# A change to a kernel

A Trainium2 kernel in raw Bass for eight cores. Each change is traced through the code before it is run; then its result is given, and at the end why.

## The inputs

The reference program's inputs, by name, type and shape, before any split over the cores:

~~~text
x: float32 [64, 128, 128]
adj: float32 [128, 128]
L0_gnn_Wg0: float32 [128, 128]
L0_gnn_bg0: float32 [128]
L0_gnn_Wg1: float32 [128, 128]
L0_gnn_bg1: float32 [128]
L0_gnn_Wih: float32 [4, 512, 128]
L0_gnn_Whh: float32 [4, 512, 128]
L0_gnn_bih: float32 [4, 512]
L0_gnn_bhh: float32 [4, 512]
L1_gnn_W1: float32 [128, 128]
L1_gnn_b1: float32 [128]
L1_gnn_W2: float32 [128, 128]
L1_gnn_b2: float32 [128]
L2_gnn_W: float32 [3, 128, 128]
L2_gnn_bias: float32 [128]
L3_gnn_Wqkv: float32 [128, 384]
L3_gnn_Wo: float32 [128, 128]
~~~

## The kernel

This version passes the check below. Parts that the changes do not touch are left out, as marked.

~~~python
from contextlib import ExitStack
import concourse.bass as bass
from concourse import mybir
F32 = mybir.dt.float32
ALU = mybir.AluOpType
ACT = mybir.ActivationFunctionType
AX = mybir.AxisListType
CORES = 8
N = 128
GB = 4
LANES = 2
GW = GB * N
SKIPS = 4
PTS = 8
H = N // 2
# ... lines 16 to 22 stand in the diff
SPLIT = 1e-10
ZERO = 1e-8
LEAST = 1e-17
NONE = 1e-31
# ... lines 27 to 29 left out
CLUSTER = 0.25
GUARD = 1e-24
CLIP = 1e15
REC_MAX = 1e7
CUT = N // 8
EPS_LAPACK = 2.0 ** -24
# ... lines 36 to 38 left out
def build(nc, x, adj, Wg0, bg0, Wg1, bg1, Wih, Whh, bih, bhh, W1, b1, W2, b2, W3, b3, Wqkv, Wo, out):
# ... lines 40 to 42 left out
    with ExitStack() as ctx:
        sbuf = lambda name, shape: ctx.enter_context(nc.sbuf_tensor(name, shape, F32))
        sem = lambda name: ctx.enter_context(nc.semaphore(name))
        bank = [ctx.enter_context(nc.psum_tensor(f"bank{i}", [128, 512], F32)) for i in range(8)]
        ident, ones, below, beside = (sbuf(n, [N, N]) for n in ("ident", "ones", "below", "beside"))
        iota_f, from_end = sbuf("iota_f", [N, N]), sbuf("from_end", [N, N])
        half_ident, off_diag = sbuf("half_ident", [N, N]), sbuf("off_diag", [N, N])
        iota_p = sbuf("iota_p", [N, 1])
        nhalf = sbuf("nhalf", [N, GB])
# ... lines 52 to 57 stand in the diff
        inv_gam, gam_rep = sbuf("inv_gam", [N, N]), sbuf("gam_rep", [N, N])
        prod, upd = sbuf("prod", [N, 3]), sbuf("upd", [N, 2])
        hc = sbuf("hc", [N, 16])
# ... lines 61 to 65 left out
        D_rep, E_rep, NE2 = sbuf("D_rep", [N, N]), sbuf("E_rep", [N, N]), sbuf("NE2", [N, N])
# ... lines 67 to 84 left out
        gam, onehot, dxs = sbuf("gam", [N, N]), sbuf("onehot", [N, N]), sbuf("dxs", [N, N])
        zdn, zup, zt = sbuf("zdn", [N, N]), sbuf("zup", [N, N]), sbuf("zt", [N, N])
        AU, E, rec = sbuf("AU", [N, N]), sbuf("E", [N, N]), sbuf("rec", [N, N])
        es, sg = sbuf("es", [N, 64]), sbuf("sg", [N, 64])
        VT, U, UT = sbuf("VT", [N, N]), sbuf("U", [N, N]), sbuf("UT", [N, N])
# ... lines 90 to 102 left out
        cell, hprev, tanhc = ([sbuf(f"{n}{L}", [N, GW]) for L in range(LANES)] for n in ("cell", "hprev", "tanhc"))
        gates = [sbuf(f"gates{L}", [N, 4, GW]) for L in range(LANES)]
        aggA = [sbuf(f"aggA{L}", [N, GW]) for L in range(LANES)]
        linA, lin1A, xs, HS, X1, P0, P1, P2, X3, XB, X2 = (
# ... lines 107 to 110 left out
        spare = gate_tiles + wnat_tiles
        matrices = wnat[:, :, :].rearrange("p a b -> p (a b)")
        G = matrices[:, 0:H // 2 * 8 * PTS].rearrange("p (j r c d f) -> p j r c d f", r=2, c=2, d=2, f=PTS)
# ... lines 114 to 117 left out
        shift = [sbuf(f"shift{L}", [N, GB]) for L in range(LANES)]
        stats = [sbuf(f"stats{L}", [N, GB, 6]) for L in range(LANES)]
        mv, ve, rstd = ([[sbuf(f"{n}{i}{L}", [N, GB] + w) for L in range(LANES)] for i in range(4)]
                        for n, w in (("mv", [2]), ("ve", []), ("rstd", [])))
        smax, ssum, srec = ([sbuf(f"{n}{L}", [N, GB]) for L in range(LANES)] for n in ("smax", "ssum", "srec"))
        ld_first, ld_adj, ld_w, ld_lstm = sem("ld_first"), sem("ld_adj"), sem("ld_w"), sem("ld_lstm")
        ld_x = [sem("ld_x0"), sem("ld_x1")]
        consts_set, const_ready = sem("consts_set"), sem("const_ready")
        e_vec, e_ten, e_pool = sem("e_vec"), sem("e_ten"), sem("e_pool")
        rows_done, rows_read = sem("rows_done"), sem("rows_read")
        wt_done, wt_read = sem("wt_done"), sem("wt_read")
        setup_done, setup_read = sem("setup_done"), sem("setup_read")
        (x_ready, w_ready, tail_and_sum_set, sumsq_done, norm_done, y_done, hh_own) = (sem(n) for n in
            ("x_ready", "w_ready", "tail_and_sum_set", "sumsq_done", "norm_done", "y_done", "hh_own"))
        upd_ready, B_updated = sem("upd_ready"), sem("B_updated")
        prod_set, beta_set, gamma_set = sem("prod_set"), sem("beta_set"), sem("gamma_set")
        q_final, qt_done, qt_read = sem("q_final"), sem("qt_done"), sem("qt_read")
        NA = ("agg", "lin", "lin1", "mix")
        pA, rA = {n: sem("pA_" + n) for n in NA}, {n: sem("rA_" + n) for n in NA}
        gate_done, gate_read, tanh_done = sem("gate_done"), sem("gate_read"), sem("tanh_done")
        c_mul, c_done, h_done = sem("c_mul"), sem("c_done"), sem("h_done")
        z2_done, root_done = sem("z2_done"), sem("root_done")
        twist_chain, sweep_chain, narrow = sem("twist_chain"), sem("sweep_chain"), sem("narrow")
        levels_set, levels_spread = sem("levels_set"), sem("levels_spread")
        cmp_ready, cmp_summed, cmp_read = sem("cmp_ready"), sem("cmp_summed"), sem("cmp_read")
        lam_in, lam_out, vec_signed, vt_ready, eig_done = (sem(n) for n in
# ... lines 144 to 149 stand in the diff
        hid_copied, bias2_added, bias3_added, sm_in, sm_max, sm_exp, sm_rec = (sem(n) for n in
            ("hid_copied", "bias2_added", "bias3_added", "sm_in", "sm_max", "sm_exp", "sm_rec"))
        LN = [{n: sem(f"ln{i}_{n}") for n in ("in", "stat", "aggr", "ve", "rstd", "shift", "out")} for i in range(4)]
        first_out, out_stored = sem("first_out"), sem("out_stored")
        FUNC = {0: ACT.Sigmoid, 1: ACT.Sigmoid, 2: ACT.Tanh, 3: ACT.Sigmoid}
        ORDER = {3: (0, 2, 3), 4: (0, 2, 1, 3)}
        lanes = range(LANES)
        FIRST, SECOND = range(GB // 2), range(GB // 2, GB)
        bank_conv = lambda L, k: bank[(0, 1, 3, 6)[2 * L + k]]
        bank_y = (bank[4], bank[5])
        bank1 = lambda L, k: bank[2 * L + k]
        bank2 = lambda L, k: bank[4 + 2 * L + k]
        by_graph = lambda a: a.rearrange("p (b n) -> p b n", n=N)
# ... lines 163 to 165 left out
        for name in NA:
            for L in lanes:
# ... lines 168 to 172 left out
        assert max(weight_at) < NSTEP
        stages, gates_before = [], 0
        for p in range(1, SKIPS + 1):
            for s in range(p):
# ... lines 177 to 183 stand in the diff
        block = ctx.enter_context(nc.Block())
        x_g = x.rearrange("b t d -> t b d")
        out_g = out.rearrange("b t d -> t b d")
        @block.sync
        def _(sp):
            sp.dma_start(adj_sb[:, :], adj).then_inc(ld_adj, 16)
            for dst, src in ((Wg0_sb, Wg0), (Wg1_sb, Wg1), (bg0_row, bg0.unsqueeze(0)), (bg1_row, bg1.unsqueeze(0))):
                sp.dma_start(dst[:, :], src).then_inc(ld_first, 16)
            for L in lanes:
                sp.dma_start(xs[L], x_g[:, L * GB:(L + 1) * GB, :]).then_inc(ld_x[L], 16)
# ... lines 194 to 197 left out
            for dst, src in ((W1_sb, W1), (W2_sb, W2), (Wo_sb, Wo)):
                sp.dma_start(dst[:, :], src).then_inc(ld_w, 16)
# ... lines 200 to 202 left out
            sp.dma_start(b2_rep[:, :], b2.unsqueeze(0).broadcast_to([N, N])).then_inc(ld_w, 16)
            sp.dma_start(b3_rep[:, :], b3.unsqueeze(0).broadcast_to([N, N])).then_inc(ld_w, 16)
            for L in lanes:
                for done, graphs in ((first_out, FIRST), (LN[3]["out"], SECOND))[::1 if L == 0 else -1]:
                    sp.wait_ge(done, L + 1)
                    sp.dma_start(out_g[:, L * GB + graphs[0]:L * GB + graphs[-1] + 1, :],
                                 OUTB[L][:, graphs[0]:graphs[-1] + 1, :]).then_inc(out_stored, 16)
            sp.wait_ge(out_stored, 16 * 2 * LANES)
        @block.scalar
        def _(act):
            act.wait_ge(rows_done, 1)
            act.activation(rows_row[:, :], bank[6][0:1, 0:N], ACT.Copy).then_inc(rows_read, 1)
            def take_up(name, L):
                k, func = {"agg": (0, ACT.Copy), "lin": (1, ACT.Relu), "lin1": (0, ACT.Copy), "mix": (1, ACT.Relu)}[name]
                src = bank_conv(L, k)[:, :]
                dst = {"agg": aggA[L][:, :], "lin": linA[L], "lin1": lin1A[L], "mix": hid[:, L * GW:(L + 1) * GW]}[name]
# ... lines 219 to 254 left out
            act.activation(QT[:, :], bank[7][:, N:2 * N], ACT.Copy).then_inc(qt_read, 1)
            act.wait_ge(levels_set, 1)
            act.activation(G[:, PAIRS:H // 2, 0, 0, :, :], spread_n(slice(PAIRS, H // 2)), ACT.Copy).then_inc(levels_spread, 1)
            def tanh(q, p, w, L):
                act.wait_ge(c_done, LANES * q + L + 1)
                act.activation(tanhc[L][:, 0:w], cell[L][:, 0:w], ACT.Tanh).then_inc(tanh_done, 1)
            for q, (p, s, nw, ng, n0) in enumerate(stages):
                w = GB * nw
                for L in lanes:
                    if q > 0:
                        act.wait_ge(h_done, LANES * (q - 1) + L + 1)
                    for k, gate in enumerate(ORDER[ng]):
                        act.wait_ge(gate_done, n0 + L * ng + k + 1)
                        act.activation(gates[L][:, k, 0:w], bank[4 * L + k][:, 0:w], FUNC[gate],
                                       bias=b_col[:, 4 * (p - 1) + gate:4 * (p - 1) + gate + 1]).then_inc(gate_read, 1)
                    if L > 0:
                        tanh(q, p, w, L - 1)
                tanh(q, p, w, LANES - 1)
# ... lines 273 to 278 stand in the diff
            def exponentials(L):
                for b in range(GB):
                    if b in (FIRST[0], SECOND[0]):
                        act.wait_ge(sm_max, 2 * L + b // len(FIRST) + 1)
                    ins = act.activation(SC[L][:, b, :], SC[L][:, b, :], ACT.Exp, bias=smax[L][:, b:b + 1],
                                         accum_out=ssum[L][:, b:b + 1])
                ins.then_inc(sm_exp, 1)
            for L in lanes:
                evac(bank1, "agg", P0, 1, L)
            for L in lanes:
# ... lines 289 to 304 left out
            for L in lanes:
                act.wait_ge(LN[3]["shift"], L + 1)
                for b in FIRST:
                    ins = act.activation(OUTB[L][:, b, :], X2[L][:, b, :], ACT.Identity, bias=shift[L][:, b:b + 1],
                                         scale=rstd[3][L][:, b:b + 1])
                ins.then_inc(first_out, 1)
        @block.gpsimd
        def _(pool):
# ... lines 313 to 337 left out
            pool.tensor_tensor(adj3T[:, 0:N], adjT[:, :], ident[:, :], ALU.mult).then_inc(e_pool, 1)
            pool.tensor_tensor(adj3T[:, N:2 * N], adjT[:, :], below[:, :], ALU.mult).then_inc(e_pool, 1)
            pool.wait_ge(e_pool, 3)
            pool.tensor_tensor(adj3T[:, 2 * N:3 * N], adjT[:, :], adj3T[:, 0:N], ALU.subtract).then_inc(e_pool, 1)
            pool.wait_ge(e_pool, 4)
            pool.tensor_tensor(adj3T[:, 2 * N:3 * N], adj3T[:, 2 * N:3 * N], adj3T[:, N:2 * N], ALU.subtract)\
                .then_inc(e_pool, 1)
            pool.affine_select(out=mask[:, :], in_=adj_sb[:, :], compare_op=ALU.is_ge, fill=NEG, base=0,
                               pattern=[[-1, N]], channel_multiplier=1).then_inc(e_pool, 1)
# ... lines 347 to 378 stand in the diff
            pool.wait_ge(z2_done, 1)
            pool.tensor_tensor(es[:, 11:12], es[:, 10:11], nhalf[:, 0:1], ALU.pow).then_inc(root_done, 1)
            for L in lanes:
                root(0, L)
            pool.wait_ge(eig_done, 2)
            for L in lanes:
                pool.wait_ge(pB["agg"], L + 1)
                pool.tensor_tensor(X1[L], X1[L], U_b2[:, :].unsqueeze(1).broadcast_to([N, GB, N]), ALU.add)\
                    .then_inc(bias2_added, 1)
            for L in lanes:
                root(1, L)
            for L in lanes:
                pool.wait_ge(LN[1]["out"], L + 1)
# ... lines 392 to 397 left out
        def _(pe):
            pe.wait_ge(const_ready, 6)
            pe.wait_ge(ld_adj, 16)
            pe.transpose(bank[0][:, 0:N], adj_sb[:, :], ident[:, :]).then_inc(e_ten, 1)
            pe.wait_ge(e_vec, 9)
            pe.matmul(bank[1][:, 0:N], ones[:, :], deg_row[:, :], start=True, stop=True).then_inc(e_ten, 1)
# ... lines 404 to 410 left out
            def convolutions():
                bk = bank_conv
                cols = lambda b: slice(b * N, (b + 1) * N)
                for L in lanes:
                    pe.wait_ge(ld_x[L], 16)
                    for b in range(GB):
                        mm = pe.matmul(bk(L, 0)[:, cols(b)], xs[L][:, b, :], adjT[:, :], start=True, stop=True)
# ... lines 418 to 493 left out
            for q, (p, s, nw, ng, n0) in enumerate(stages):
                w = GB * nw
                if q == CMP_BEFORE:
                    pe.wait_ge(cmp_ready, 1)
                    pe.matmul(bank[3][:, 0:N], ones[:, :], gam[:, :], start=True, stop=True).then_inc(cmp_summed, 1)
# ... lines 499 to 503 left out
                for L in lanes:
                    if s == 0 and q > 0:
                        pe.wait_ge(h_done, LANES * (q - 1) + L + 1)
                    if q > 0:
                        pe.wait_ge(gate_read, stages[q - 1][4] + (L + 1) * stages[q - 1][3])
                    out_k = [bank[4 * L + k][:, 0:w] for k in range(ng)]
                    for k, gate in enumerate(ORDER[ng]):
                        mm = pe.matmul(out_k[k].rearrange("p (b w) -> p b w", w=nw), WihT[:, 4 * (p - 1) + gate, :],
                                       windows(p, L, s), start=True, stop=s == 0)
                        if s == 0:
                            mm.then_inc(gate_done, 1)
                    if s > 0:
                        pe.wait_ge(h_done, LANES * (q - 1) + L + 1)
                        for k, gate in enumerate(ORDER[ng]):
                            pe.matmul(out_k[k], WhhT[:, 4 * (p - 1) + gate, :], hprev[L][:, 0:w],
                                      start=False, stop=True).then_inc(gate_done, 1)
            pe.wait_ge(gate_read, gates_before)
# ... lines 521 to 531 stand in the diff
            pe.matmul(bank[7][:, 0:N], ones[:, :], deg_row[:, :], start=True, stop=True).then_inc(lam_out, 1)
            pe.wait_ge(vt_ready, 1)
# ... lines 534 to 550 stand in the diff
            pe.wait_ge(e_pool, 6)
            def each(banks, name, k, L, lhsT, rhs, waits):
                for s in waits:
                    pe.wait_ge(s, L + 1)
                for b in range(GB):
                    o = banks(L, k)[:, b * N:(b + 1) * N]
                    if rhs is None:
                        mm = pe.transpose(o, lhsT[L][:, b, :], ident[:, :])
                    else:
                        mm = pe.matmul(o, lhsT[L][:, b, :], rhs(b), start=True, stop=True)
                mm.then_inc(pB[name], 1)
            def whole(banks, name, k, L, lhsT, src, waits):
                for s in waits:
                    pe.wait_ge(s, L + 1)
                pe.matmul(banks(L, k)[:, :], lhsT, flat(src[L]), start=True, stop=True).then_inc(pB[name], 1)
# ... lines 566 to 569 left out
            def mix_split(L):
                for k in range(3):
                    pe.wait_ge(rB[f"split{k}"], L + 1)
                for b in range(GB):
                    for k, Y in enumerate((Y0, Y1, Y2)):
                        mm = pe.matmul(bank2(L, 1)[:, b * N:(b + 1) * N], Y[L][:, b, :], W3_sb[:, k, :],
# ... lines 576 to 618 left out
        def _(v):
# ... lines 620 to 741 left out
            v.sem_inc(qt_read, 1)
# ... lines 743 to 753 left out
            v.tensor_scalar(E_rep[:, :], E_rep[:, :], by_width, WIDTH, ALU.mult, ALU.mult)
            v.tensor_scalar(level_D[:, 0, :], D_rep[:, :], by_width, WIDTH, ALU.mult, ALU.mult)
            step(v.tensor_scalar(es[:, 0:1], es[:, 0:1], -1e-5, by_width, ALU.add, ALU.mult))
            v.tensor_tensor(NE2[:, :], E_rep[:, :], E_rep[:, :], ALU.mult)
            v.tensor_scalar(level_D[:, 1, :], D_rep[:, ::-1], by_width, WIDTH, ALU.mult, ALU.mult)
            step(v.tensor_scalar(es[:, 0:1], es[:, 0:1], WIDTH, -FIRST_STEP, ALU.mult, ALU.add))
            v.tensor_scalar(level_n[:, 0, 1:N], NE2[:, 0:N - 1], E2_MIN, -1.0, ALU.max, ALU.mult)
            v.tensor_scalar(level_n[:, 1, :], NE2[:, ::-1], E2_MIN, -1.0, ALU.max, ALU.mult).then_inc(levels_set, 1)
# ... lines 762 to 767 stand in the diff
                def __call__(self, ins):
                    self.c += 1
                    ins.then_inc(self.sem, 1)
                    v.wait_ge(self.sem, self.c)
                def mark(self, ins):
                    self.c += 1
                    ins.then_inc(self.sem, 1)
                    return self.c
                def need(self, mark):
# ... lines 777 to 783 stand in the diff
                    seg = slice(PAIRS * s_, PAIRS * (s_ + 1))
                    wide = lambda a: a[:, seg, :].unsqueeze(3).broadcast_to([N, PAIRS, 2, PTS])
                    shift_all = shifts[:, :].unsqueeze(1).unsqueeze(1).broadcast_to([N, PAIRS, 2, PTS])
                    odd = odd_diff[s_ % 2][:, :, :, :]
                    if i == 0:
                        ins = v.tensor_tensor(G[:, seg, 0, 1, :, :], wide(even_D), shift_all, ALU.subtract)
                    elif i == 1:
                        ins = v.tensor_tensor(odd, wide(odd_D), shift_all, ALU.subtract)
                    elif i == 2:
                        link.need(marks[s_, 1])
                        ins = v.tensor_tensor(G[:, seg, 1, 1, :, :], odd, G[:, seg, 0, 1, :, :], ALU.mult)
                    elif i == 3:
                        ins = v.tensor_tensor(G[:, seg, 1, 0, :, :], odd, wide(even_n), ALU.mult)
                    else:
                        link.need(marks[s_, 2])
                        ins = v.tensor_tensor(G[:, seg, 1, 1, :, :], G[:, seg, 1, 1, :, :], wide(odd_n), ALU.add)
# ... lines 800 to 808 left out
                for s_ in range(SEGS):
# ... lines 810 to 821 left out
                    def between(slot):
# ... lines 823 to 827 left out
                        elif slot < 4:
                            build(s_ + 1, slot)
                        elif slot == PAIRS:
                            marks["mags"] = link.mark(v.scalar_tensor_tensor(
                                mags[:, :, :], P[:, PAIRS:PAIRS + 2, :], -1.0, P[:, PAIRS:PAIRS + 2, :], ALU.mult, ALU.max))
                        elif slot == PAIRS + 1:
                            link.need(marks["mags"])
                            marks["mag"] = link.mark(v.scalar_tensor_tensor(
                                mags[:, 0, :], mags[:, 0, :], TINY, mags[:, 1, :], ALU.max, ALU.max))
                        elif slot == PAIRS + 2:
                            link.need(marks["mag"])
# ... lines 839 to 844 stand in the diff
                        at_terms = link.mark(v.tensor_tensor(
                            terms[:, :, :, :], G[:, PAIRS * s_ + i, :, :, :, :].rearrange("p r c d f -> p r c (d f)"),
                            P[:, 2 * i:2 * i + 2, :].unsqueeze(1).broadcast_to([N, 2, 2, 2 * PTS]), ALU.mult))
# ... lines 848 to 854 left out
                last = polys[:, H // SEG - 1, :, :]
# ... lines 856 to 861 left out
                link.mark(v.tensor_scalar(mags[:, 1, 0:PTS], mags[:, 1, 0:PTS], 0.0, 0.5, ALU.is_ge, ALU.subtract))
                link(v.scalar_tensor_tensor(mags[:, 0, 0:PTS], mags[:, 0, PTS:2 * PTS], level_n[:, 0, H:H + 1], mags[:, 0, 0:PTS],
# ... lines 864 to 866 left out
                    at_counts = link.mark(v.tensor_scalar(cmpb[:, :, f], cmpb[:, :, f], 0.0, None, ALU.is_lt, ALU.add,
                                                          accum_out=cnt[:, f:f + 1]))
                link.need(at_counts)
# ... lines 870 to 881 stand in the diff
                                 accum_out=es[:, 4:5]))
# ... lines 883 to 897 stand in the diff
            pairs_D = G2[:, :, 0, 1, :]
            v.tensor_scalar(pairs_D, even_D, es[:, 5:6], None, ALU.subtract)
            v.tensor_copy(G2[:, :, 0, 0, :], even_n)
            v.tensor_scalar(dxs[:, :], level_D[:, 0, :], es[:, 5:6], None, ALU.subtract)
            odd = zt[:, :].rearrange("p (j d) -> p j d", d=2)
            link(v.tensor_scalar(odd, odd_D, es[:, 5:6], None, ALU.subtract))
# ... lines 904 to 913 left out
            for r in range(2):
                v.tensor_copy(quads(r), by_half(first[:, :, r, :, :]))
                for k in range(2):
                    ins = v.tensor_tensor(part[k][:, :, r, :, :], second[:, :, r, k, :].unsqueeze(2).broadcast_to([N, N // 4, 2, 2]),
                                          first[:, :, k, :, :], ALU.mult)
            link(ins)
            for r in range(2):
                ins = v.tensor_tensor(quads(2 + r), by_half(part[0][:, :, r, :, :]), by_half(part[1][:, :, r, :, :]), ALU.add)
            link(ins)
            for r in range(4):
                for k in range(2):
                    ins = v.tensor_tensor(part8[k][:, :, r, :, :],
# ... lines 926 to 997 left out
            at_least = link.mark(v.tensor_reduce(es[:, 8:9], zt[:, :], AX.X, ALU.min))
# ... lines 999 to 1010 left out
            at_ends = link.mark(v.tensor_copy(zup[:, N - 1:N], onehot[:, N - 1:N]))
            v.scalar_tensor_tensor(from_end[:, :], gam[:, :], 1.0, onehot[:, :], ALU.mult, ALU.mult, accum_out=es[:, 12:13])
            link.need(at_ends)
            link(v.tensor_tensor(zdn[:, :], zdn[:, :], onehot[:, :], ALU.subtract))
            link(v.tensor_tensor(zt[:, :], zdn[:, :], zup[:, :], ALU.add))
            v.scalar_tensor_tensor(gam[:, :], zt[:, :], 1.0, zt[:, :], ALU.mult, ALU.mult,
                                   accum_out=es[:, 10:11]).then_inc(z2_done, 1)
            def norm_stats(i, src, L, graphs=range(GB)):
                v.wait_ge(LN[i]["in"], L + 1)
                for b in graphs:
# ... lines 1021 to 1026 stand in the diff
                    ins = v.bn_aggr(mv[i][L][:, b, :], stats[L][:, b, :])
                ins.then_inc(LN[i]["aggr"], 1)
            def norm_eps(i, L):
                v.wait_ge(LN[i]["aggr"], L + 1)
                v.tensor_scalar(ve[i][L][:, :], mv[i][L][:, :, 1], LN_EPS, None, ALU.add).then_inc(LN[i]["ve"], 1)
            def norm_scale(i, src, dst, L, graphs=range(GB)):
                v.wait_ge(LN[i]["rstd"], L + 1)
                for b in graphs:
                    ins = v.tensor_scalar(dst[L][:, b, :], src[L][:, b, :], mv[i][L][:, b, 0:1],
# ... lines 1036 to 1162 stand in the diff
            link(v.tensor_reduce(es[:, 59:60], U[:, :], AX.X, ALU.add))
            v.tensor_scalar(U_b2[:, :], b2_rep[:, :], es[:, 59:60], None, ALU.mult).then_inc(eig_done, 1)
            def add_up(name, i, banks, k, src, dst, bias, L):
                v.wait_ge(pB[name], L + 1)
                v.wait_ge(bias, L + 1)
                v.tensor_tensor(dst[L], by_graph(banks(L, k)[:, :]), src[L], ALU.add).then_inc(LN[i]["in"], 1)
                norm_stats(i, dst, L)
            def spread(i, L):
                norm_aggr(i, L)
# ... lines 1172 to 1182 left out
            for L in lanes:
                if L > 0:
                    for name, dst, k in (("qk", XM, 1), ("val", VV, 0)):
                        v.wait_ge(pB[name], L + 1)
                        v.tensor_copy(dst[L], by_graph(bank2(L, k)[:, :])).then_inc(rB[name], 1)
                v.wait_ge(pB["score"], L + 1)
# ... lines 1189 to 1230 left out
    graphs = inputs["x"].shape[0] // CORES
# ... lines 1232 to 1243 left out
~~~

## The check

Each version is built for the chip and then run in the instruction-level simulator with its race detector on. The run must end, and the outputs must be finite and agree with the reference within bounds. A version can fail by a data race, a semaphore race, a deadlock, NaN or inf, wrong values, a read of memory that it has not written, or a refusal by the build. The simulator fills memory that was never written with NaN and refuses most reads of bytes that still belong to an earlier tile.

## Change 1, to the kernel above

~~~diff
--- before.py
+++ after.py
@@ -16,7 +16,6 @@
 SEG = 16
 BLOCK = 8
 REFINE = 2
-SWEEPS = 2
 LN_EPS = 1e-5
 NEG = -1e30
 TINY = 1e-30
@@ -52,6 +51,7 @@
         adj_sb, adjT = sbuf("adj_sb", [N, N]), sbuf("adjT", [N, N])
         adj3T = sbuf("adj3T", [N, 3 * N])
         mask = sbuf("mask", [N, N])
+        chosen = ctx.enter_context(nc.sbuf_tensor("chosen", [N, 8], mybir.dt.uint32))
         lap, deg_row, hs = sbuf("lap", [N, N]), sbuf("deg_row", [N, N]), sbuf("hs", [N, 8])
         BQ = sbuf("BQ", [N, 2, N])
         xrow = [sbuf(f"xrow{i}", [N, N]) for i in range(2)]
@@ -144,6 +144,8 @@
             ("lam_in", "lam_out", "vec_signed", "vt_ready", "eig_done"))
         vec_ready, rf_in, rf_AU, rf_S, rf_C, rf_UE, rf_EU, rf_chain = (sem(n) for n in
             ("vec_ready", "rf_in", "rf_AU", "rf_S", "rf_C", "rf_UE", "rf_EU", "rf_chain"))
+        rf_gamma, basis_done, basis_copied, basis_squared = (sem(n) for n in
+            ("rf_gamma", "basis_done", "basis_copied", "basis_squared"))
         NB = ("back", "agg", "lin", "lout", "spec", "split0", "split1", "split2", "mixs", "xT", "qk", "val", "score",
               "attT", "att")
         pB, rB = {n: sem("pB_" + n) for n in NB}, {n: sem("rB_" + n) for n in NB}
@@ -177,7 +179,7 @@
                 ng = 3 if s == 0 else 4
                 stages.append((p, s, N // p, ng, gates_before))
                 gates_before += ng * LANES
-        CMP_BEFORE = 1
+        CMP_BEFORE = 4
         def windows(p, L, s):
             v4 = hid[:, :].rearrange("p (b t) -> p b t", t=N)[:, L * GB:(L + 1) * GB, 0:N // p * p]
             return v4.rearrange("p b (w q) -> p b w q", q=p)[:, :, :, s]
@@ -273,6 +275,18 @@
             for L in lanes:
                 act.wait_ge(h_done, LANES * (len(stages) - 1) + L + 1)
                 act.activation(HS[L], by_graph(hid[:, L * GW:(L + 1) * GW]), ACT.Copy).then_inc(hid_copied, 1)
+            def first_norm(L):
+                act.wait_ge(LN[0]["shift"], L + 1)
+                for b in range(GB):
+                    ins = act.activation(X1[L][:, b, :], bank1(L, 0)[:, b * N:(b + 1) * N], ACT.Identity,
+                                         bias=shift[L][:, b:b + 1], scale=rstd[0][L][:, b:b + 1])
+                ins.then_inc(LN[0]["out"], 1)
+            first_norm(0)
+            act.wait_ge(basis_done, 1)
+            act.activation(zt[:, :], bank[1][:, 0:N], ACT.Copy).then_inc(basis_copied, 1)
+            act.wait_ge(basis_copied, 1)
+            act.activation(onehot[:, :], zt[:, :], ACT.Square).then_inc(basis_squared, 1)
+            first_norm(1)
             def evac(src_bank, name, dst, k, L, func=ACT.Copy, **kw):
                 act.wait_ge(pB[name], L + 1)
                 act.activation(dst[L], by_graph(src_bank(L, k)[:, :]), func, **kw).then_inc(rB[name], 1)
@@ -347,32 +361,6 @@
             for k in range(NSTEP):
                 pool.wait_ge(sumsq_done, k + 1)
                 pool.tensor_tensor(norm2[:, :], sumsq4[:, :], half_col[:, :], ALU.pow).then_inc(norm_done, 1)
-            muls = 0
-            def hidden(q, p, s, nw, ng, L):
-                pool.wait_ge(tanh_done, LANES * q + L + 1)
-                o, tc = gates[L][:, ng - 1, 0:GB * nw], tanhc[L][:, 0:GB * nw]
-                if s < p - 1:
-                    dst = hprev[L][:, 0:GB * nw]
-                else:
-                    dst = windows(p, L, s)
-                    o, tc = (a.rearrange("p (b w) -> p b w", w=nw) for a in (o, tc))
-                pool.tensor_tensor(dst, o, tc, ALU.mult).then_inc(h_done, 1)
-            for q, (p, s, nw, ng, n0) in enumerate(stages):
-                for L in lanes:
-                    c = cell[L][:, 0:GB * nw]
-                    gi, gg, gf = (gates[L][:, k, 0:GB * nw] for k in range(3))
-                    pool.wait_ge(gate_read, n0 + L * ng + (2 if s == 0 else 3))
-                    if s == 0:
-                        pool.tensor_tensor(c, gi, gg, ALU.mult).then_inc(c_done, 1)
-                    else:
-                        pool.tensor_tensor(gi, gi, gg, ALU.mult).then_inc(c_mul, 1)
-                        pool.tensor_tensor(c, gf, c, ALU.mult).then_inc(c_mul, 1)
-                        muls += 2
-                        pool.wait_ge(c_mul, muls)
-                        pool.tensor_tensor(c, c, gi, ALU.add).then_inc(c_done, 1)
-                    if L > 0:
-                        hidden(q, p, s, nw, ng, L - 1)
-                hidden(q, p, s, nw, ng, LANES - 1)
             def root(i, L):
                 pool.wait_ge(LN[i]["ve"], L + 1)
                 pool.tensor_tensor(rstd[i][L][:, :], ve[i][L][:, :], nhalf[:, 0:GB], ALU.pow).then_inc(LN[i]["rstd"], 1)
@@ -521,11 +509,13 @@
             for L in lanes:
                 pe.wait_ge(hid_copied, L + 1)
                 for b in range(GB):
-                    mm = pe.transpose(bank1(L, 0)[:, b * N:(b + 1) * N], HS[L][:, b, :], ident[:, :])
+                    o = bank1(L, 0)[:, b * N:(b + 1) * N]
+                    pe.matmul(o, HS[L][:, b, :], ident[:, :], start=True, stop=False)
+                    mm = pe.matmul(o, ident[:, :], xs[L][:, b, :], start=False, stop=True)
                 mm.then_inc(pB["back"], 1)
-            def keep_clock(times):
+            def keep_clock(times, spare=1):
                 for _ in range(times):
-                    pe.matmul(bank[1][:, 0:N], ident[:, :], ident[:, :], start=True, stop=True)
+                    pe.matmul(bank[spare][:, 0:N], ident[:, :], ident[:, :], start=True, stop=True)
             pe.wait_ge(vec_ready, 1)
             pe.transpose(bank[3][:, 0:N], zt[:, :], ident[:, :]).then_inc(e_ten, 1)
             pe.wait_ge(lam_in, 1)
@@ -534,17 +524,23 @@
             pe.matmul(bank[4][:, 0:N], QT[:, :], VT[:, :], start=True, stop=True).then_inc(e_ten, 1)
             pe.matmul(bank[5][:, 0:N], VT[:, :], QT[:, :], start=True, stop=True).then_inc(e_ten, 1)
             for r in range(REFINE):
+                last = r == REFINE - 1
                 pe.wait_ge(rf_in, 3 * r + 1)
                 pe.matmul(bank[4][:, 0:N], lap[:, :], U[:, :], start=True, stop=True).then_inc(rf_AU, 1)
                 pe.matmul(bank[3][:, 0:N], U[:, :], U[:, :], start=True, stop=True).then_inc(rf_S, 1)
+                if last:
+                    pe.matmul(bank[1][:, 0:N], U[:, :], BQ[:, 1, :], start=True, stop=True).then_inc(basis_done, 1)
                 pe.wait_ge(rf_in, 3 * r + 2)
                 pe.matmul(bank[5][:, 0:N], U[:, :], AU[:, :], start=True, stop=True).then_inc(rf_C, 1)
+                pe.wait_ge(rf_gamma, r + 1)
+                if not last:
+                    pe.matmul(bank[4][:, 0:N], UT[:, :], gam[:, :], start=True, stop=False)
+                pe.matmul(bank[6][:, 0:N], gam[:, :], UT[:, :], start=True, stop=False)
                 pe.wait_ge(rf_in, 3 * r + 3)
-                pe.matmul(bank[4][:, 0:N], UT[:, :], E[:, :], start=True, stop=True).then_inc(rf_UE, 1)
-                pe.matmul(bank[6][:, 0:N], E[:, :], UT[:, :], start=True, stop=True).then_inc(rf_EU, 1)
-            pe.wait_ge(rf_in, 3 * REFINE + 1)
-            pe.matmul(bank[3][:, 0:N], U[:, :], BQ[:, 1, :], start=True, stop=True).then_inc(e_ten, 1)
-            keep_clock(10)
+                if not last:
+                    pe.matmul(bank[4][:, 0:N], UT[:, :], E[:, :], start=False, stop=True).then_inc(rf_UE, 1)
+                pe.matmul(bank[6][:, 0:N], E[:, :], UT[:, :], start=False, stop=True).then_inc(rf_EU, 1)
+            keep_clock(4, 3)
             pe.wait_ge(vec_signed, 1)
             pe.transpose(bank[4][:, 0:N], UT[:, :], ident[:, :]).then_inc(e_ten, 1)
             pe.wait_ge(eig_done, 1)
@@ -762,6 +758,38 @@
             v.memset(es[:, 2:3], FIRST_STEP)
             step(v.tensor_scalar(es[:, 3:4], iota_p[:, :], WIDTH / N, es[:, 0:1], ALU.mult, ALU.add))
             step(v.tensor_scalar(shifts[:, :], steps_f[:, :], FIRST_STEP, es[:, 3:4], ALU.mult, ALU.add))
+            def recurrence():
+                muls = 0
+                for q, (p, s, nw, ng, n0) in enumerate(stages):
+                    w = GB * nw
+                    for L in lanes:
+                        c = cell[L][:, 0:w]
+                        gi, gg, gf = (gates[L][:, k, 0:w] for k in range(3))
+                        v.wait_ge(gate_read, n0 + L * ng + 2)
+                        if s == 0:
+                            v.tensor_tensor(c, gi, gg, ALU.mult).then_inc(c_done, 1)
+                            yield
+                            continue
+                        v.tensor_tensor(gi, gi, gg, ALU.mult).then_inc(c_mul, 1)
+                        yield
+                        v.wait_ge(gate_read, n0 + L * ng + 3)
+                        v.tensor_tensor(c, gf, c, ALU.mult).then_inc(c_mul, 1)
+                        yield
+                        muls += 2
+                        v.wait_ge(c_mul, muls)
+                        v.tensor_tensor(c, c, gi, ALU.add).then_inc(c_done, 1)
+                        yield
+                    for L in lanes:
+                        o, tc = gates[L][:, ng - 1, 0:w], tanhc[L][:, 0:w]
+                        if s < p - 1:
+                            dst = hprev[L][:, 0:w]
+                        else:
+                            dst = windows(p, L, s)
+                            o, tc = (a.rearrange("p (b w) -> p b w", w=nw) for a in (o, tc))
+                        v.wait_ge(tanh_done, LANES * q + L + 1)
+                        v.tensor_tensor(dst, o, tc, ALU.mult).then_inc(h_done, 1)
+                        yield
+            lstm = recurrence()
             class Link:
                 def __init__(self, sem):
                     self.sem, self.c = sem, 0
@@ -777,7 +805,7 @@
                     v.wait_ge(self.sem, mark)
                 def end(self):
                     v.sem_clear(range(self.sem.num, self.sem.num + 1))
-            def sweep():
+            def sweep(lstm_slots):
                 link = Link(sweep_chain)
                 marks = {}
                 def build(s_, i):
@@ -839,6 +867,8 @@
                             marks["scale"] = link.mark(v.reciprocal(scl[:, :], mags[:, 0, :]))
                         elif slot == SEG - 1:
                             build(s_ + 1, 4)
+                        if slot in lstm_slots[s_]:
+                            next(lstm)
                     for i in range(PAIRS):
                         if i > 0:
                             link.need(marks["state"])
@@ -870,12 +900,16 @@
                 return link
             v.wait_ge(wt_done, 8)
             step(v.tensor_copy(G[:, 0:PAIRS, 0, 0, :, :], spread_n(slice(0, PAIRS))))
-            link = sweep()
+            link = sweep(((12,), (4, 5, 11), (4, 5, 11, 12), (7, 8, 9, 10, 11, 12, 13, 14)))
             link.end()
             v.tensor_scalar(gam[:, :], iota_f[:, :], cnt[:, 0:1], None, ALU.is_ge).then_inc(cmp_ready, 1)
+            next(lstm)
+            next(lstm)
             v.wait_ge(cmp_summed, 1)
             step(v.tensor_scalar(onehot[:, :], bank[3][:, 0:N], -1.0, iota_p[:, :], ALU.add, ALU.is_equal))
             v.sem_inc(cmp_ready, 1)
+            next(lstm)
+            next(lstm)
             v.wait_ge(cmp_summed, 2)
             v.tensor_scalar(es[:, 7:8], bank[3][:, N:N + 1], float(PTS), None, ALU.mult)
             step(v.tensor_scalar(junk_v[:, 0:PTS], bank[3][:, N + 1:N + 1 + PTS], iota_p[:, :], None, ALU.is_le, ALU.add,
@@ -883,15 +917,17 @@
             v.sem_inc(cmp_read, 1)
             step(v.scalar_tensor_tensor(es[:, 4:5], es[:, 7:8], -float(PTS), es[:, 4:5], ALU.add, ALU.add))
             step(v.scalar_tensor_tensor(es[:, 0:1], es[:, 4:5], FIRST_STEP, es[:, 0:1], ALU.mult, ALU.add))
-            with v.Fori(0, SWEEPS):
+            EARLY, LATE = (4, 5, 6, 7), (11, 12, 13, 14)
+            for slots in ((LATE, EARLY, EARLY + LATE, (7, 8, 13, 14)), (EARLY + LATE, LATE, EARLY, (4, 5, 6, 7, 9, 10, 12, 14))):
                 link = Link(narrow)
                 link(v.tensor_scalar(es[:, 2:3], es[:, 2:3], 1.0 / (PTS + 1), None, ALU.mult))
                 link(v.tensor_scalar(shifts[:, :], steps_f[:, :], es[:, 2:3], es[:, 0:1], ALU.mult, ALU.add))
-                inner = sweep()
+                inner = sweep(slots)
                 link(v.tensor_scalar(cnt[:, :], cnt[:, :], iota_p[:, :], None, ALU.is_le, ALU.add, accum_out=es[:, 4:5]))
                 link(v.scalar_tensor_tensor(es[:, 0:1], es[:, 4:5], es[:, 2:3], es[:, 0:1], ALU.mult, ALU.add))
                 inner.end()
                 link.end()
+            assert next(lstm, None) is None
             v.tensor_scalar(es[:, 18:19], es[:, 2:3], -1.0, None, ALU.mult)
             step(v.scalar_tensor_tensor(es[:, 5:6], es[:, 2:3], 0.5, es[:, 0:1], ALU.mult, ALU.add))
             link = Link(twist_chain)
@@ -1021,6 +1057,16 @@
                     ins = v.bn_stats(stats[L][:, b, :], src[L][:, b, :])
                 if GB - 1 in graphs:
                     ins.then_inc(LN[i]["stat"], 1)
+            def first_stats(L, graphs):
+                v.wait_ge(pB["back"], L + 1)
+                for b in graphs:
+                    ins = v.bn_stats(stats[L][:, b, :], bank1(L, 0)[:, b * N:(b + 1) * N])
+                if GB - 1 in graphs:
+                    ins.then_inc(LN[0]["stat"], 1)
+            def norm_shift(i, L):
+                v.wait_ge(LN[i]["rstd"], L + 1)
+                v.scalar_tensor_tensor(shift[L][:, :], mv[i][L][:, :, 0], -1.0, rstd[i][L][:, :], ALU.mult, ALU.mult)\
+                    .then_inc(LN[i]["shift"], 1)
             def norm_aggr(i, L):
                 v.wait_ge(LN[i]["stat"], L + 1)
                 for b in range(GB):
@@ -1036,127 +1082,125 @@
                                           rstd[i][L][:, b:b + 1], ALU.subtract, ALU.mult)
                 if GB - 1 in graphs:
                     ins.then_inc(LN[i]["out"], 1)
-            def residual(L):
-                v.wait_ge(pB["back"], L + 1)
-                v.wait_ge(ld_x[L], 16)
-                v.tensor_tensor(X1[L], by_graph(bank1(L, 0)[:, :]), xs[L], ALU.add).then_inc(LN[0]["in"], 1)
             lam_row = bank[7][:, 0:N]
+            couplings = E_rep[:, CUT - 1:N - 1:CUT]
+            sgn_E, sums, half_sgn_v, quarters, halves, torn, least_torn, sign = (
+                sg[:, i:j] for i, j in ((0, 7), (7, 14), (14, 21), (21, 25), (25, 27), (27, 30), (30, 31), (31, 32)))
+            right_quarter, right_half, cut_holds = (chosen[:, i:j] for i, j in ((0, 2), (2, 3), (3, 6)))
             link = Link(rf_chain)
             v.wait_ge(z2_done, 1)
-            link(v.reciprocal(es[:, 13:14], es[:, 10:11]))
-            link(v.tensor_tensor(es[:, 13:14], es[:, 13:14], es[:, 12:13], ALU.mult))
+            link.mark(v.reciprocal(es[:, 13:14], es[:, 10:11]))
+            at_sign_E = link.mark(v.tensor_scalar(sgn_E, couplings, 0.0, 2.0, ALU.is_ge, ALU.mult))
+            first_stats(0, range(1))
+            link.need(at_sign_E - 1)
+            at_shift = link.mark(v.tensor_tensor(es[:, 13:14], es[:, 13:14], es[:, 12:13], ALU.mult))
+            link.need(at_sign_E)
+            at_sign_E = link.mark(v.tensor_scalar(sgn_E, sgn_E, -1.0, None, ALU.add))
+            link.need(at_shift)
             at_shift = link.mark(v.tensor_scalar(es[:, 13:14], es[:, 13:14], es[:, 2:3], es[:, 18:19], ALU.min, ALU.max))
             v.wait_ge(root_done, 1)
             v.tensor_scalar(zt[:, :], zt[:, :], es[:, 11:12], None, ALU.mult).then_inc(vec_ready, 1)
             link.need(at_shift)
             link(v.tensor_tensor(es[:, 5:6], es[:, 13:14], es[:, 5:6], ALU.add))
+            v.tensor_scalar(deg_row[:, :], ident[:, :], es[:, 5:6], es[:, 14:15], ALU.mult, ALU.mult).then_inc(lam_in, 1)
             at_lam = link.mark(v.tensor_tensor(es[:, 16:17], es[:, 5:6], es[:, 14:15], ALU.mult))
-            v.tensor_scalar(deg_row[:, :], ident[:, :], es[:, 5:6], es[:, 14:15], ALU.mult, ALU.mult).then_inc(lam_in, 1)
-            residual(0)
             v.wait_ge(e_ten, 5)
             v.tensor_copy(VT[:, :], bank[3][:, 0:N]).then_inc(vt_ready, 1)
-            residual(1)
+            first_stats(0, range(1, GB))
             link.need(at_lam)
             v.wait_ge(lam_out, 1)
             at_differences = link.mark(v.tensor_scalar(rec[:, :], lam_row, es[:, 16:17], GUARD, ALU.subtract, ALU.add))
+            at_least = link.mark(v.tensor_scalar(least_torn, lam_row[:, N - 1:N], 8 * EPS_LAPACK / 2 ** 0.5, es[:, 15:16],
+                                                 ALU.mult, ALU.mult))
             v.wait_ge(e_ten, 6)
-            at_U = link.mark(v.tensor_copy(U[:, :], bank[4][:, 0:N]))
-            link.need(at_U)
-            v.sem_inc(rf_in, 1)
-            link.need(at_differences)
-            at_rec = link.mark(v.reciprocal(rec[:, :], rec[:, :]))
+            v.tensor_copy(U[:, :], bank[4][:, 0:N]).then_inc(rf_in, 1)
+            norm_aggr(0, 0)
             for r in range(REFINE):
+                v.wait_ge(rf_in, 3 * r + 1)
+                at_Ulam = link.mark(v.tensor_tensor(zdn[:, :], U[:, :], lam_row, ALU.mult))
                 if r == 0:
+                    link.need(at_differences)
+                    link.mark(v.reciprocal(rec[:, 0:H], rec[:, 0:H]))
                     v.wait_ge(e_ten, 7)
-                    link.mark(v.tensor_copy(UT[:, :], bank[5][:, 0:N]))
+                    at_UT = link.mark(v.tensor_copy(UT[:, :], bank[5][:, 0:N]))
                 else:
                     v.wait_ge(rf_EU, r)
-                    link.mark(v.tensor_tensor(UT[:, :], UT[:, :], bank[6][:, 0:N], ALU.add))
-                at_Ulam = link.mark(v.tensor_tensor(zdn[:, :], U[:, :], lam_row, ALU.mult))
+                    at_UT = link.mark(v.tensor_tensor(UT[:, :], UT[:, :], bank[6][:, 0:N], ALU.add))
+                    first_stats(1, SECOND)
+                v.wait_ge(rf_AU, r + 1)
+                link.need(at_Ulam)
+                v.tensor_tensor(AU[:, :], bank[4][:, 0:N], zdn[:, :], ALU.subtract).then_inc(rf_in, 1)
+                if r == 0:
+                    norm_eps(0, 0)
+                    at_rec = link.mark(v.reciprocal(rec[:, H:N], rec[:, H:N]))
+                v.wait_ge(rf_S, r + 1)
+                v.scalar_tensor_tensor(gam[:, :], bank[3][:, 0:N], -0.5, half_ident[:, :], ALU.mult, ALU.add)\
+                    .then_inc(rf_gamma, 1)
                 if r == 0:
                     link.need(at_rec)
-                    link.mark(v.tensor_scalar(rec[:, :], rec[:, :], REC_MAX, -REC_MAX, ALU.min, ALU.max))
-                    norm_stats(0, X1, 0, FIRST)
+                    at_rec = link.mark(v.tensor_scalar(rec[:, :], rec[:, :], REC_MAX, -REC_MAX, ALU.min, ALU.max))
+                    link.need(at_rec)
                 else:
-                    norm_scale(0, X1, X1, 0, FIRST)
-                v.wait_ge(rf_AU, r + 1)
-                link.need(at_Ulam)
-                link(v.tensor_tensor(AU[:, :], bank[4][:, 0:N], zdn[:, :], ALU.subtract))
-                v.sem_inc(rf_in, 1)
-                v.wait_ge(rf_S, r + 1)
-                link.mark(v.scalar_tensor_tensor(gam[:, :], bank[3][:, 0:N], -0.5, half_ident[:, :], ALU.mult, ALU.add))
-                if r == 0:
-                    norm_stats(0, X1, 0, SECOND)
-                else:
-                    norm_scale(0, X1, X1, 0, SECOND)
-                v.wait_ge(rf_C, r + 1)
-                link(v.tensor_tensor(E[:, :], bank[5][:, 0:N], rec[:, :], ALU.mult))
-                at_square = link.mark(v.tensor_tensor(zup[:, :], E[:, :], E[:, :], ALU.mult))
-                v.tensor_tensor(E[:, :], E[:, :], gam[:, :], ALU.subtract)
-                link.need(at_square)
-                link(v.scalar_tensor_tensor(zup[:, :], zup[:, :], CLUSTER ** 2, off_diag[:, :], ALU.is_le, ALU.mult))
-                link(v.tensor_tensor(E[:, :], E[:, :], zup[:, :], ALU.mult))
-                link(v.tensor_tensor(E[:, :], E[:, :], gam[:, :], ALU.add))
-                v.sem_inc(rf_in, 1)
-                if r == 0:
-                    norm_aggr(0, 0)
-                    norm_stats(0, X1, 1)
-                    norm_eps(0, 0)
                     norm_aggr(0, 1)
                     norm_eps(0, 1)
-                else:
-                    norm_scale(0, X1, X1, 1, FIRST)
-                v.wait_ge(rf_UE, r + 1)
-                link(v.tensor_tensor(U[:, :], U[:, :], bank[4][:, 0:N], ALU.add))
-                v.sem_inc(rf_in, 1)
+                    v.wait_ge(basis_copied, 1)
+                    at_sums = link.mark(v.tensor_tensor(sums, zt[:, CUT:N:CUT], sgn_E, ALU.mult))
+                    link.need(at_sums)
+                    at_sums = link.mark(v.tensor_tensor(sums, sums, zt[:, CUT - 1:N - 1:CUT], ALU.add))
+                v.wait_ge(rf_C, r + 1)
+                at_E = link.mark(v.tensor_tensor(E[:, :], bank[5][:, 0:N], rec[:, :], ALU.mult))
+                if r > 0:
+                    link.need(at_sums)
+                    at_torn = link.mark(v.tensor_tensor(torn, sums[:, 1:6:2], couplings[:, 1:6:2], ALU.mult))
+                link.need(at_E)
+                at_square = link.mark(v.tensor_tensor(zup[:, :], E[:, :], E[:, :], ALU.mult))
+                v.wait_ge(rf_gamma, r + 1)
+                at_E = link.mark(v.tensor_tensor(E[:, :], E[:, :], gam[:, :], ALU.subtract))
+                link.need(at_square)
+                at_near = link.mark(v.scalar_tensor_tensor(zup[:, :], zup[:, :], CLUSTER ** 2, off_diag[:, :], ALU.is_le,
+                                                           ALU.mult))
+                if r > 0:
+                    link.need(at_torn)
+                    at_torn = link.mark(v.tensor_tensor(torn, torn, torn, ALU.mult))
+                link.need(at_E)
+                link.need(at_near)
+                v.tensor_tensor(E[:, :], E[:, :], zup[:, :], ALU.mult).then_inc(rf_in, 1)
+                if r == 0:
+                    link.need(at_least)
+                    at_least = link.mark(v.tensor_tensor(least_torn, least_torn, least_torn, ALU.mult))
+                    norm_shift(0, 0)
+                    first_stats(1, FIRST)
+                    v.wait_ge(rf_UE, r + 1)
+                    v.tensor_tensor(U[:, :], U[:, :], bank[4][:, 0:N], ALU.add).then_inc(rf_in, 1)
+            v.wait_ge(basis_squared, 1)
+            at_quarters = link.mark(v.tensor_reduce(quarters, onehot[:, :].rearrange("p (q i) -> p q i", q=4), AX.X, ALU.add))
+            at_signs = link.mark(v.tensor_scalar(half_sgn_v, sums, 0.0, 0.5, ALU.is_ge, ALU.subtract))
+            link.need(at_torn)
+            link.need(at_least)
+            at_holds = link.mark(v.tensor_tensor(cut_holds, torn, least_torn.broadcast_to([N, 3]), ALU.is_gt))
+            link.need(at_quarters)
+            at_right = link.mark(v.tensor_tensor(right_quarter, quarters[:, 1::2], quarters[:, 0::2], ALU.is_gt))
+            at_halves = link.mark(v.tensor_tensor(halves, quarters[:, 0::2], quarters[:, 1::2], ALU.add))
+            link.need(at_signs)
+            link.need(at_right)
+            at_first = link.mark(v.copy_predicated(half_sgn_v[:, 0::4], right_quarter, half_sgn_v[:, 2::4]))
+            link.need(at_halves)
+            at_right = link.mark(v.tensor_tensor(right_half, halves[:, 1:2], halves[:, 0:1], ALU.is_gt))
+            link.need(at_holds)
+            link.need(at_first)
+            link(v.copy_predicated(half_sgn_v[:, 0::4], cut_holds[:, 0::2], half_sgn_v[:, 1::4]))
+            link.need(at_right)
+            link(v.copy_predicated(half_sgn_v[:, 0:1], right_half, half_sgn_v[:, 4:5]))
+            link(v.copy_predicated(half_sgn_v[:, 0:1], cut_holds[:, 1:2], half_sgn_v[:, 3:4]))
+            at_sign = link.mark(v.tensor_scalar(sign, half_sgn_v[:, 0:1], -2.0, None, ALU.mult))
+            link.need(at_UT)
+            link.need(at_sign)
+            at_signed = link.mark(v.tensor_scalar(zdn[:, :], UT[:, :], sign, None, ALU.mult))
+            norm_shift(0, 1)
             v.wait_ge(rf_EU, REFINE)
-            link.mark(v.tensor_tensor(UT[:, :], UT[:, :], bank[6][:, 0:N], ALU.add))
-            couplings = E_rep[:, CUT - 1:N - 1:CUT]
-            sgn_E, sums, half_sgn_v, quarters, halves, right_quarter, right_half = (
-                sg[:, i:j] for i, j in ((0, 7), (7, 14), (14, 21), (21, 25), (25, 27), (27, 29), (29, 30)))
-            torn, cut_holds, least_torn, d1, e1, d2, e2, d3, e3, d4, e4 = (
-                sg[:, i:j] for i, j in ((30, 33), (33, 36), (36, 37), (37, 39), (39, 41), (41, 43), (43, 45), (45, 46),
-                                        (46, 47), (47, 48), (48, 49)))
-            link(v.tensor_scalar(sgn_E, couplings, 0.0, 2.0, ALU.is_ge, ALU.mult))
-            v.tensor_scalar(least_torn, lam_row[:, N - 1:N], 8 * EPS_LAPACK / 2 ** 0.5, es[:, 15:16], ALU.mult, ALU.mult)
-            link(v.tensor_scalar(sgn_E, sgn_E, -1.0, None, ALU.add))
-            link.mark(v.tensor_tensor(least_torn, least_torn, least_torn, ALU.mult))
-            norm_scale(0, X1, X1, 1, SECOND)
+            link.need(at_signed)
+            v.scalar_tensor_tensor(UT[:, :], bank[6][:, 0:N], sign, zdn[:, :], ALU.mult, ALU.add).then_inc(vec_signed, 1)
             v.wait_ge(e_ten, 8)
-            Z = bank[3][:, 0:N]
-            at_sums = link.mark(v.tensor_tensor(sums, Z[:, CUT:N:CUT], sgn_E, ALU.mult))
-            at_copy = link.mark(v.tensor_copy(zt[:, :], Z))
-            link.need(at_sums)
-            at_sums = link.mark(v.tensor_tensor(sums, sums, Z[:, CUT - 1:N - 1:CUT], ALU.add))
-            link.need(at_copy)
-            at_squares = link.mark(v.tensor_tensor(gam[:, :], zt[:, :], zt[:, :], ALU.mult))
-            link.need(at_sums)
-            at_torn = link.mark(v.tensor_tensor(torn, sums[:, 1:6:2], couplings[:, 1:6:2], ALU.mult))
-            link.mark(v.tensor_scalar(half_sgn_v, sums, 0.0, 0.5, ALU.is_ge, ALU.subtract))
-            link.need(at_squares)
-            at_quarters = link.mark(v.tensor_reduce(quarters, gam[:, :].rearrange("p (q i) -> p q i", q=4), AX.X, ALU.add))
-            link.need(at_torn)
-            at_torn = link.mark(v.tensor_tensor(torn, torn, torn, ALU.mult))
-            link.need(at_quarters)
-            v.tensor_tensor(right_quarter, quarters[:, 1::2], quarters[:, 0::2], ALU.is_gt)
-            at_d1 = link.mark(v.tensor_tensor(d1, half_sgn_v[:, 2::4], half_sgn_v[:, 0::4], ALU.subtract))
-            at_halves = link.mark(v.tensor_tensor(halves, quarters[:, 0::2], quarters[:, 1::2], ALU.add))
-            link.need(at_d1)
-            at_d1 = link.mark(v.tensor_tensor(d1, d1, right_quarter, ALU.mult))
-            link.need(at_halves)
-            v.tensor_tensor(right_half, halves[:, 1:2], halves[:, 0:1], ALU.is_gt)
-            v.tensor_tensor(cut_holds, torn, least_torn.broadcast_to([N, 3]), ALU.is_gt)
-            link.need(at_d1)
-            link(v.tensor_tensor(e1, d1, half_sgn_v[:, 0::4], ALU.add))
-            link(v.tensor_tensor(d2, half_sgn_v[:, 1::4], e1, ALU.subtract))
-            link(v.tensor_tensor(d2, d2, cut_holds[:, 0::2], ALU.mult))
-            link(v.tensor_tensor(e2, d2, e1, ALU.add))
-            link(v.tensor_tensor(d3, e2[:, 1:2], e2[:, 0:1], ALU.subtract))
-            link(v.scalar_tensor_tensor(e3, d3, right_half, e2[:, 0:1], ALU.mult, ALU.add))
-            link(v.tensor_tensor(d4, half_sgn_v[:, 3:4], e3, ALU.subtract))
-            link(v.scalar_tensor_tensor(e4, d4, cut_holds[:, 1:2], e3, ALU.mult, ALU.add))
-            v.tensor_scalar(UT[:, :], UT[:, :], e4, -2.0, ALU.mult, ALU.mult).then_inc(vec_signed, 1)
-            v.wait_ge(e_ten, 9)
             v.tensor_copy(U[:, :], bank[4][:, 0:N]).then_inc(eig_done, 1)
             v.wait_ge(eig_done, 1)
             v.wait_ge(ld_w, 16 * 8)
~~~

### Trace

1. Hunks in order.
- `SWEEPS` goes. `chosen`, a uint32 [128, 8] tile, arrives. Four semaphores arrive: `rf_gamma`, `basis_done`, `basis_copied`, `basis_squared`. `CMP_BEFORE` goes from 1 to 4 (bank 3).
- ACT: `first_norm` reads banks 0 and 2 and writes X1; bank 1 is copied to `zt` and squared to `onehot`.
- Pool: the LSTM elementwise block goes.
- PE: the residual is accumulated in banks 0 and 2; `gam` and `E` are accumulated separately in banks 4 and 6; the basis product moves to bank 1 in the last refinement; `keep_clock` gains a bank argument.
- DVE: the `recurrence` generator, the `sweep` slots, the unrolled narrowing loop, `first_stats`, `norm_shift`, and a reordered refinement with `copy_predicated`.

2. Does the generator run exactly to its end? The stages are 10: four with s == 0 and six with s > 0. An s == 0 stage yields 2 + 2 = 4; another yields 3·2 + 2 = 8. The total is 16 + 48 = 64. The slots of the first sweep are 1 + 3 + 4 + 8 = 16, then 4 explicit `next` calls, then 4 + 4 + 8 + 4 = 20, then 8 + 4 + 4 + 8 = 24. The sum is 64. `assert next(lstm, None) is None` would hold even for an unfinished generator, because `yield` gives None, but the hand count makes call 65 the exhausting one. The slots lie between 4 and 14, and `slot == SEG - 1` shows that slots reach 15. The head of `between` is left out.

3. Can the interleaving deadlock? Sixteen calls cover stages 0 (4), 1 (4) and 2 (8). None needs stage 4, which is where PE now waits `cmp_ready` 1. After the sweep DVE increments `cmp_ready`, then runs the two c products of stage 3. PE has `h_done` 6 from call 16 and issues the stage 3 gates; at q = 4 it meets `cmp_ready` 1 and increments `cmp_summed`. DVE computes `onehot`, increments `cmp_ready`, and runs two h products, which need `tanh_done` 7 and 8; ACT gives those from `c_done` 7 and 8. `cmp_summed` 2 follows. No cycle appears.

4. Inside a stage, ACT does lane 0 gates, lane 1 gates, tanh 0, tanh 1. DVE does c of lane 0, c of lane 1, h 0, h 1. The thresholds match: `n0 + L * ng + 2` for gi and gg, `+ 3` for gf, since `ORDER[4] = (0, 2, 1, 3)`. The o gate precedes tanh in ACT's strict FIFO. `muls` is 2 after the first s > 0 lane, 4 after the second and 24 at the last, and each pair increments `c_mul` twice. Reading the old c is ordered by the earlier `tanh_done` wait, since ACT had waited `c_done`. ACT refills gates only after `h_done`.

5. Bank 3 at `CMP_BEFORE = 4`. Stage 2 wrote it at L = 0, k = 3; the stage 3 wait on `gate_read` of stage 2 closes that read. Stage 3 has three gates and leaves bank 3 alone. Stage 4 has four, and its input matmuls go into bank 3 before any `h_done` wait. Does PE wait `cmp_read` before them? The old stage 1 had only three gates, so a wait placed one stage later would have been enough then. The lines after `cmp_summed` are left out, so this stays open as a risk and is not a finding.

6. The narrowing loop is unrolled. Each pass makes a new `Link` and ends in `inner.end()` and `link.end()`. The last marks are waited through `link(...)` and `link.need(at_counts)`, and only DVE uses these semaphores. This closes.

7. Residual: `HS.T @ ident` plus `ident.T @ xs` is the transpose plus xs. The groups of one bank run one after another, so the next `start=True` clears bits, not data; the Trainium skill's PSUM page says so. `xs` was already waited through `ld_x` by PE in the convolutions.

8. First norm. `first_stats(0, range(1))` and `range(1, GB)` cover four graphs, and the last increments `stat`. `norm_aggr(0, 0)`, `norm_eps(0, 0)`, pool `root(0, 0)` and `norm_shift(0, 0)` lead to ACT `first_norm(0)`. Lane 1 takes FIRST at r = 0 and SECOND at r = 1, then aggr, eps, root and shift. ACT stands at `basis_done` between the two, which PE gives at r = 1 straight after `rf_in` 4. DVE's increment to 4 follows `norm_shift(0, 0)` and does not depend on ACT. (mean·-1)·rstd as bias and rstd as scale is the normalisation.

9. `rf_in`: the U copy makes 1; AU 2, E 3, U 4; then AU 5, E 6. PE waits 1, 2, 3, 4, 5, 6 and no longer 7. `rf_gamma` reaches 1 and 2. `e_ten` gives 5, 6, 7, and the final transpose gives 8, matching `v.wait_ge(e_ten, 8)`.

10. Banks in the refinement. Bank 4 takes the `gam` product after `rf_in` 3r+2, so AU has been read. Bank 6 at r = 1 takes its start after `rf_in` 5, behind the UT addition that read it; DVE is strict FIFO, so the later AU increment covers it. The same holds for bank 5 and the UT copy at r = 0. Bank 3 is rewritten at r = 1 and by `keep_clock(4, 3)` only after `rf_gamma`. The two open accumulations are in different banks. The sum `UT.T @ gam + UT.T @ E` with E = (E − gam)·mask equals the old product.

11. Same-engine reads after writes on DVE, where the Trainium skill's VectorE page says DRAIN is no fence. U is waited by `rf_in` 3r+1, zdn by `at_Ulam`, gam by `rf_gamma`. The halves of rec are covered by `at_rec`, whose count includes the earlier half. E, zup and torn each have a `need`. UT at r = 1 is ordered through `rf_EU` 1, as PE read it. Final UT writing waits `rf_EU` 2, and zdn waits `at_signed`.

12. `zt` and `onehot` on ACT. The last PE read of `zt` is the transpose before `e_ten` 5, ahead of `basis_done` in PE order; DVE's reads of `onehot` precede `vec_ready`. ACT waits `basis_copied` before Square, and DVE waits `basis_copied` and `basis_squared`. Bank 1 was free after `gate_read`, and the product's reader finishes before `eig_done`.

13. Sign selection. `half_sgn_v[:, 0::4]` is columns 0 and 4, `2::4` is 2 and 6, `1::4` is 1 and 5, with two-column masks. The old e1, e2, e3, e4 selections map onto these copies, with `half_sgn_v[:, 4:5]` as e2[1] and `3:4` as the middle cut. The masks are uint32 from `is_gt`. Each operand starts at partition 0, and `link` orders every copy. The factor −2 moves into `sign`, and `bank6 * sign + UT * sign` equals the old product.

14. Numerics: the basis product now uses U after one refinement. Only signs, the `is_gt` comparisons of `quarters` and `halves`, and a threshold test on `torn` read it, so a wrong column would need a near-tie; that is possible but unsupported by any line.

15. Forecast. No printed line shows a fault. The riskiest new access is stage 4's bank 3 write against the DVE comparison reads, whose `cmp_read` wait is left out; second is the sign from the earlier U. The riskiest printed one, bank 6 restarted under the UT addition, is closed by `rf_in` 5. A pass is the likelier result.

Verdict before the run: it passes the check (chance of passing: 73 in 100).

### Result

The version passed the check. It also gave the right result on a Trainium2 chip.

## Why change 1 passed

A near version failed with a data race:

~~~text
RaceCondition: Single-core race (core 0)
WRITE(UT) without proper synchronization with prior op READ(UT) which is PE instruction #376, but this WRITE is only synchronized with PE instructions through #374.
Prior Instruction I-2001 :  PE Matmult wait:S[rf_in]>=6 out=[dt.float32@bank6_set:[[512, 128], [1, 128]]] in=[dt.float32@UT_set:[[128, 128], [1, 128]], dt.float32@E_set:[[128, 128], [1, 128]]] start_tensor_calc=False stop_tensor_calc=True tile_size=(128, 128) tile_position=(0, 0)  update:S[rf_EU]++1
[cut]
~~~

From that version to this one:

~~~diff
--- before.py
+++ after.py
@@ -1196,8 +1196,9 @@
             link.need(at_UT)
             link.need(at_sign)
-            link(v.tensor_scalar(UT[:, :], UT[:, :], sign, None, ALU.mult))
+            at_signed = link.mark(v.tensor_scalar(zdn[:, :], UT[:, :], sign, None, ALU.mult))
             norm_shift(0, 1)
             v.wait_ge(rf_EU, REFINE)
-            v.scalar_tensor_tensor(UT[:, :], bank[6][:, 0:N], sign, UT[:, :], ALU.mult, ALU.add).then_inc(vec_signed, 1)
+            link.need(at_signed)
+            v.scalar_tensor_tensor(UT[:, :], bank[6][:, 0:N], sign, zdn[:, :], ALU.mult, ALU.add).then_inc(vec_signed, 1)
             v.wait_ge(e_ten, 8)
             v.tensor_copy(U[:, :], bank[4][:, 0:N]).then_inc(eig_done, 1)
~~~

The easiest place to break is the final sign step on `UT`. In the last refinement PE still reads `UT` in `pe.matmul(bank[6][:, 0:N], E[:, :], UT[:, :], start=False, stop=True).then_inc(rf_EU, 1)`, and DVE wants to scale by `sign` before that product is known to be done. This version writes the scaled copy to `zdn`, not `UT`: `v.tensor_scalar(zdn[:, :], UT[:, :], sign, None, ALU.mult)`. Two reads of `UT` need no order between them. The only later write of `UT` stands behind `v.wait_ge(rf_EU, REFINE)` and `link.need(at_signed)`.

The near version scaled `UT` in place before that wait. Its message names that pair: a WRITE of `UT` against the PE Matmult that waits `rf_in` >= 6, reads `UT` and `E`, and updates `rf_EU`. DVE was synchronised with PE only through #374, while the read is #376. The message supplies the rule: a write must be ordered after a prior read on another engine. The code supplies the missing edge, `rf_EU`.

`zdn` is free as scratch. Only DVE uses it in the printed refinement lines, and the AU subtraction that last read it completes before `rf_in` reaches 5, which PE needs before it issues the product that DVE awaits as `rf_C` 2, ahead of the copy.

The trace in hindsight. The forecast was right. Step 11 holds the deciding facts, "Final UT writing waits `rf_EU` 2, and zdn waits `at_signed`", but it never says that the earlier scaling must avoid `UT` because PE may still read it. Step 15 therefore ranked other places as riskiest.

Step 12 is true in "DVE's reads of `onehot` precede `vec_ready`" for the old contents, which is what the overwrite by ACT needs. The new contents are read later, by `v.tensor_reduce(quarters, onehot[:, :]...)`, after the `basis_squared` wait that the same step names.

Step 5 rested on left-out lines, and step 14 on an estimate of near-ties. The pass settles both for the checker: no bank 3 race was reported and the signs stayed within bounds. The chip run gave the right result as well.

To carry over. When work on a buffer is moved ahead of the wait for another engine's last read of it, check whether the moved instruction writes that buffer; sending its result to a free scratch tile leaves only a read before the wait.
